# A change to a kernel

A Trainium2 kernel in Tile. Each change is traced through the code before it is run; then its result is given, and at the end why.

## The inputs

From the reference program:

~~~python
kernel_name = 'mk_flamingo_gated_d1_seqx_r4_651f52'
~~~

The reference program's inputs, by name, type and shape:

~~~text
x: float32 [8, 256, 512]
ctx_2048: float32 [8, 256, 512]
g_xattn: float32 [1]
g_ffn: float32 [1]
L0_xattn_encoding: float32 [2, 1, 1, 512, 16]
L0_xattn_Wq: float32 [256, 256]
L0_xattn_bq: float32 [256]
L0_xattn_Wk: float32 [256, 256]
L0_xattn_bk: float32 [256]
L0_xattn_Wv: float32 [256, 256]
L0_xattn_bv: float32 [256]
L0_xattn_Wm: float32 [256, 256]
L0_xattn_bm: float32 [256]
L0_ffn_gate_w: float32 [512, 8]
L0_ffn_w0: float32 [8, 512, 1024]
L0_ffn_w1: float32 [8, 512, 1024]
L0_ffn_wo: float32 [8, 1024, 512]
L0_ffn_decoder_segment_ids: int32 [4, 512]
L0_ffn_decoder_positions: int32 [4, 512]
~~~

## The kernel

This version passes the check below.

~~~python
from contextlib import ExitStack
import concourse.bass as bass
import concourse.tile as tile
from concourse import mybir
from concourse.masks import make_identity
from concourse._compat import with_exitstack
FP = mybir.dt.float32
AF = mybir.ActivationFunctionType
ALU = mybir.AluOpType
AX = mybir.AxisListType
PSUM = bass.MemoryType.PSUM
P = 128
B, C, N = 8, 256, 512
H, HD = 16, 16
HG = P // HD
NG = H // HG
SLOT = 32
NS = P // SLOT
CC = C // P
NCH = N // P
UNITS = 2 * NG
E, M = 8, 1024
DC = N // P
MC = M // P
NT = B * CC
TOK = B * C
EPS = 1e-5
CAP = 576
HALF = CAP // 2
CT = CAP // P
REST = CAP - CT * P
ROWS = -(-(CAP + -(-(TOK - CAP) // P) * P) // P) * P
ROW = N + 1 + E
NOBODY = 1 << 20
I32 = mybir.dt.int32
SGN, MASK, BQ, BQ2, BK, BK2, BM, GATES, REV, NCOLS = 0, 1, 9, 11, 13, 15, 17, 19, 21, 29
NOVER = -(-(TOK - CAP) // P)
@with_exitstack
def gated_cross_attention_moe(
    ctx: ExitStack,
    tc: tile.TileContext,
    x: bass.AP,
    kv: bass.AP,
    wq: bass.AP,
    wq2: bass.AP,
    wk: bass.AP,
    wk2: bass.AP,
    wv: bass.AP,
    wm: bass.AP,
    enc: bass.AP,
    bv: bass.AP,
    cols: bass.AP,
    gate_w: bass.AP,
    w0: bass.AP,
    w1: bass.AP,
    wo: bass.AP,
    out: bass.AP,
):
    nc = tc.nc
    const = ctx.enter_context(tc.tile_pool(name="const", bufs=1))
    keep = ctx.enter_context(tc.tile_pool(name="keep", bufs=1))
    const = ctx.enter_context(tc.tile_pool(name="const", bufs=1))
    keep = ctx.enter_context(tc.tile_pool(name="keep", bufs=1))
    xres = {}
    taken = keep.tile([P, E], FP, tag="taken", name="taken")
    ident = const.tile([P, P], FP, tag="ident", name="ident")
    make_identity(nc, ident)
    neg_half = const.tile([P, CC], FP, tag="neg_half", name="neg_half")
    nc.gpsimd.memset(neg_half, -0.5)
    col = const.tile([P, NCOLS], FP, tag="col", name="col")
    tg = const.tile([P, 2], FP, tag="tg", name="tg")
    tbm = const.tile([P, CC], FP, tag="tbm", name="tbm")
    gw = const.tile([P, DC, E], FP, tag="gw", name="gw")
    rev_w = col[:, REV : REV + E].unsqueeze(1).to_broadcast([P, CC, E])
    def steps(name, n, first, step, down=0):
        whole = const.tile([P, n], I32, tag=f"{name}_i", name=f"{name}_i")
        nc.gpsimd.iota(whole, [[step, n]], base=first, channel_multiplier=down)
        t = const.tile([P, n], FP, tag=name, name=name)
        nc.gpsimd.tensor_copy(t, whole)
        return t, whole
    base = steps("base", E, 0, ROWS)[0]
    over = steps("over", NOVER, CAP, P)[0]
    beyond = steps("beyond", E, CAP, 0, 1)[0]
    number = steps("number", NT, 0, P, 1)[1]
    base_w = base.unsqueeze(1).to_broadcast([P, CC, E])
    before = const.tile([P, P], FP, tag="before", name="before")
    nc.gpsimd.memset(before, 1.0)
    nc.gpsimd.affine_select(before, before, [[1, P]], ALU.is_gt, 0.0, base=0, channel_multiplier=-1)
    ones = const.tile([P, P], FP, tag="ones", name="ones")
    nc.gpsimd.memset(ones, 1.0)
    nc.gpsimd.memset(taken, 0.0)
    spare = const.tile([P, 2, NS], FP, tag="spare", name="spare")
    nc.gpsimd.memset(spare, 0.0)
    for par in range(2):
        nc.gpsimd.affine_select(
            spare[:, par, :],
            spare[:, par, :],
            [[-SLOT, NS]],
            ALU.not_equal,
            1.0,
            base=-HD * (1 - par),
            channel_multiplier=1,
        )
    spare_col = const.tile([P, 2], FP, tag="spare_col", name="spare_col")
    nc.vector.tensor_reduce(spare_col, spare, AX.X, ALU.add)
    half_col = const.tile([P, 2], FP, tag="half_col", name="half_col")
    dram = ctx.enter_context(tc.tile_pool(name="dram", bufs=1, space=bass.MemoryType.DRAM))
    rows = dram.tile([E * ROWS, ROW], FP, tag="rows", name="rows")
    out_rows = out.rearrange("b c n -> (b c) n")
    def layer_norm(pool, eng, dst, srcs, part=""):
        mv = pool.tile([P, CC, 2], FP, tag="mv" + part, name="mv")
        for c in range(CC):
            st = pool.tile([P, 6], FP, tag="st" + part, name="st")
            nc.vector.bn_stats(st, srcs[c])
            nc.vector.bn_aggr(mv[:, c, :], st)
        rstd = pool.tile([P, CC], FP, tag="rstd" + part, name="rstd")
        nc.gpsimd.tensor_scalar(rstd, mv[:, :, 1], EPS, None, ALU.add)
        nc.gpsimd.tensor_tensor(rstd, rstd, neg_half, ALU.pow)
        for c in range(CC):
            eng.tensor_scalar(
                dst[:, c, :N], srcs[c], mv[:, c, 0:1], rstd[:, c : c + 1], ALU.subtract, ALU.mult
            )
    w_even = ctx.enter_context(tc.tile_pool(name="w_even", bufs=1))
    def load_matrix(pool, name, src, e):
        t = pool.tile([P, src.shape[1], src.shape[3]], FP, tag=name, name=f"{name}_{e}")
        nc.sync.dma_start(out=t, in_=src[e].rearrange("c p m -> p c m"))
        return t
    w0 = w0.rearrange("e (c p) m -> e c p m", p=P)
    w1 = w1.rearrange("e (c p) m -> e c p m", p=P)
    wo = wo.rearrange("e (c p) m -> e c p m", p=P)
    firsts = []
    scatters = []
    def matrices(e, pool):
        return tuple(load_matrix(pool, *m, e) for m in (("w0", w0), ("w1", w1), ("wo", wo)))
    with ExitStack() as att:
        xp = att.enter_context(tc.tile_pool(name="att_x", bufs=3))
        wp = att.enter_context(tc.tile_pool(name="att_w", bufs=1))
        p1 = att.enter_context(tc.tile_pool(name="att_1", bufs=1))
        p2 = att.enter_context(tc.tile_pool(name="att_2", bufs=2))
        p4 = att.enter_context(tc.tile_pool(name="att_4", bufs=4))
        ps_s = att.enter_context(tc.tile_pool(name="ps_s", bufs=3, space=PSUM))
        ps_1 = att.enter_context(tc.tile_pool(name="ps_1", bufs=1, space=PSUM))
        nobody = wp.tile([P, ROW], FP, tag="nobody", name="nobody")
        nc.gpsimd.memset(nobody, 0.0)
        nc.gpsimd.memset(nobody[:, N : N + 1].bitcast(I32), NOBODY)
        vones = [
            wp.tile([P, NCH, H, 2 * HD], FP, tag=f"vones{i}", name=f"vones{i}") for i in range(2)
        ]
        for t in vones:
            nc.gpsimd.memset(t[:, :, :, HD:], 1.0)
        nms = [wp.tile([P, NCH, P], FP, tag=f"nm{par}", name=f"nm{par}") for par in range(2)]
        for t in nms:
            nc.gpsimd.memset(t, 0.0)
        def clear(e):
            at = e * ROWS
            nc.sync.dma_start(
                out=rows[at : at + CT * P, :].rearrange("(r p) c -> p r c", p=P),
                in_=nobody.unsqueeze(1).to_broadcast([P, CT, ROW]),
            )
            nc.sync.dma_start(out=rows[at + CT * P : at + CAP, :], in_=nobody[:REST, :])
        def load_x(b):
            for c in range(CC):
                t = xp.tile([P, N], FP, tag=f"x{c}", name=f"x{b}_{c}")
                nc.sync.dma_start(out=t, in_=x[b, c * P : (c + 1) * P, :])
                xres[b * CC + c] = t
        def load_ctx(b):
            t = p2.tile([P, CC, N], FP, tag="ctx", name=f"ctx{b}")
            nc.sync.dma_start(out=t, in_=kv[b].rearrange("(c p) n -> p c n", p=P))
            return t
        def weight(name, src, shape):
            t = wp.tile(shape, FP, tag=name, name=name)
            nc.sync.dma_start(out=t, in_=src)
            return t
        def square(name, src):
            return weight(name, src.rearrange("(c p) o -> p c o", p=P), [P, CC, C])
        ctxs = {}
        ctxs[0] = load_ctx(0)
        wk_s = square("wk", wk)
        load_x(0)
        nc.sync.dma_start(out=col, in_=cols)
        wq_s = square("wq", wq)
        f = weight("f", enc.rearrange("f p n -> p f n"), [P, 2, N])
        wv_s = square("wv", wv)
        bv_s = weight("bv", bv.rearrange("(g p) -> p g", p=P), [P, CC])
        wm_s = square("wm", wm)
        nc.sync.dma_start(out=gw, in_=gate_w.rearrange("(c p) e -> p c e", p=P))
        nc.scalar.activation(tg, col[:, GATES : GATES + 2], AF.Tanh)
        nc.vector.tensor_scalar(f[:, 1, :], f[:, 1, :], col[:, SGN : SGN + 1], None, ALU.mult)
        for par in range(2):
            nc.vector.tensor_reduce(
                half_col[:, par : par + 1], col[:, MASK + par : MASK + HG : 2], AX.X, ALU.add
            )
        nc.vector.tensor_scalar(half_col, half_col, float(HD**0.5), None, ALU.mult)
        def bank():
            return ps_1.tile([P, N], FP, tag="m", name="m")
        def constant_bias():
            ps = bank()
            for c in range(CC):
                for g in range(NG):
                    nc.tensor.matmul(
                        ps[:, c : c + 1],
                        lhsT=wm_s[:, g, c * P : (c + 1) * P],
                        rhs=bv_s[:, g : g + 1],
                        start=(g == 0),
                        stop=(g == NG - 1),
                    )
            nc.vector.tensor_tensor(tbm, ps[:, :CC], col[:, BM : BM + CC], ALU.add)
            nc.vector.tensor_scalar(tbm, tbm, tg[:, 0:1], None, ALU.mult)
        xns, straight, turned, qs, ks, keys = {}, {}, {}, {}, {}, {}
        qas, es, avs_, outs, ats, pays, logit = {}, {}, {}, {}, {}, {}, {}
        def query_norm(b):
            xns[b] = p1.tile([P, CC, N], FP, tag="xn", name=f"xn{b}")
            eng = nc.gpsimd if b else nc.vector
            layer_norm(p2, eng, xns[b], [xres[b * CC + c] for c in range(CC)])
        def loads(b):
            load_x(b)
            ctxs[b] = load_ctx(b)
        def turn(b, name, g):
            src, w, bias = (xns[b], wq_s, BQ) if name == "q" else (ctxs[b], wk_s, BK)
            ps = bank()
            for c in range(CC):
                nc.tensor.matmul(
                    ps,
                    lhsT=w[:, c, g * P : (g + 1) * P],
                    rhs=src[:, c, :],
                    start=(c == 0),
                    stop=(c == CC - 1),
                )
            t = p4.tile([P, N], FP, tag="straight", name="straight")
            nc.scalar.activation(t, ps, AF.Identity, bias=col[:, bias + g : bias + g + 1])
            swapped = p4.tile([P, N], FP, tag="swapped", name="swapped")
            for i in range(2):
                nc.sync.dma_start(out=swapped[i::2, :], in_=t[1 - i :: 2, :])
            straight[b, name, g], turned[b, name, g] = t, swapped
        def rotate(b, name, g):
            eng = nc.vector if (b, name, g) == (0, "k", 0) else nc.gpsimd
            t, swapped = straight.pop((b, name, g)), turned.pop((b, name, g))
            a = p1.tile([P, N], FP, tag=f"a{name}", name="a")
            eng.tensor_tensor(a, t, f[:, 0, :], ALU.mult)
            eng.tensor_tensor(swapped, swapped, f[:, 1, :], ALU.mult)
            if name == "q":
                qs[b, g] = p1.tile([P, N], FP, tag=f"q{g}", name="q")
                eng.tensor_tensor(qs[b, g], a, swapped, ALU.add)
                return
            eng.tensor_tensor(a, a, swapped, ALU.add)
            for par in range(2):
                t = p1.tile([P, N], FP, tag=f"k{g}{par}", name="k")
                eng.tensor_scalar(
                    t,
                    a,
                    half_col[:, par : par + 1],
                    spare_col[:, par : par + 1],
                    ALU.mult,
                    ALU.add,
                )
                ks[UNITS * b + 2 * g + par] = t
        def values(b, mp):
            ps = bank()
            for i in range(2):
                mc = 2 * mp + i
                for c in range(CC):
                    nc.tensor.matmul(
                        ps[:, i * C : (i + 1) * C],
                        lhsT=ctxs[b][:, c, mc * P : (mc + 1) * P],
                        rhs=wv_s[:, c, :],
                        start=(c == 0),
                        stop=(c == CC - 1),
                    )
            for i in range(2):
                nc.scalar.copy(
                    vones[b % 2][:, 2 * mp + i, :, :HD],
                    ps[:, i * C : (i + 1) * C].rearrange("p (h d) -> p h d", d=HD),
                )
        def slot(j):
            return slice(j * SLOT, (j + 1) * SLOT)
        def spare_of(u):
            return HD * (1 - u % 2)
        def scores(u, i, jp):
            q, k = qs[u // UNITS, u // 2 % 2], ks[u]
            nm = nms[u % 2]
            ps = ps_s.tile([P, 2, N], FP, tag="s", name="s")
            for j in range(2):
                sl = slot(2 * jp + j)
                nc.tensor.matmul(
                    ps[:, j, :],
                    lhsT=q[sl, i * P : (i + 1) * P],
                    rhs=k[sl, :],
                    start=True,
                    stop=True,
                )
            at = 2 * jp * SLOT + spare_of(u)
            nc.vector.tensor_reduce(
                nm[:, i, at : at + SLOT + 1 : SLOT], ps, AX.X, ALU.max, negate=True
            )
        def lower(u):
            nm = nms[u % 2]
            ps = bank()
            for i in range(NCH):
                nc.tensor.transpose(ps[:, i * P : (i + 1) * P], nm[:, i, :], ident)
            qa = p2.tile([P, N], FP, tag="qa", name="qa")
            nc.vector.tensor_tensor(qa, ps, qs[u // UNITS, u // 2 % 2], ALU.add)
            qas[u] = qa
        def exponentials(u, mc, jp):
            if (u, mc) not in es:
                es[u, mc] = p4.tile([P, NS, N], FP, tag="e", name="e")
            ps = ps_s.tile([P, 2, N], FP, tag="s", name="s")
            for j in range(2):
                sl = slot(2 * jp + j)
                nc.tensor.matmul(
                    ps[:, j, :],
                    lhsT=ks[u][sl, mc * P : (mc + 1) * P],
                    rhs=qas[u][sl, :],
                    start=True,
                    stop=True,
                )
            nc.scalar.activation(
                es[u, mc][:, 2 * jp : 2 * jp + 2, :], ps, AF.Exp, scale=float(HD**-0.5)
            )
        def attend(u, mc):
            b, g, par = u // UNITS, u // 2 % 2, u % 2
            if mc == 0:
                avs_[u] = ps_1.tile([P, N], FP, tag="av", name="av")
            e = es.pop((u, mc))
            for j in range(NS):
                nc.tensor.matmul(
                    avs_[u][slot(j), :],
                    lhsT=vones[b % 2][:, mc, g * HG + 2 * j + par, :],
                    rhs=e[:, j, :],
                    start=(mc == 0),
                    stop=(mc == NCH - 1),
                )
            if mc == NCH - 1:
                t = p1.tile([P, N], FP, tag="avs", name="avs")
                nc.scalar.copy(t, avs_[u])
                avs_[u] = t
        def normalise(u):
            b, g, par = u // UNITS, u // 2 % 2, u % 2
            t = avs_.pop(u)
            ps = bank()
            for i in range(NCH):
                nc.tensor.transpose(ps[:, i * P : (i + 1) * P], t[:, i * P : (i + 1) * P], ident)
            by = ps.rearrange("p (i j d) -> p i j d", i=NCH, d=SLOT)
            rec = p2.tile([P, NCH, NS], FP, tag="rec", name="rec")
            nc.vector.reciprocal(rec, by[:, :, :, HD])
            if par == 0:
                outs[b, g] = p2.tile([P, NCH, NS, 2, HD], FP, tag="o", name="o")
            nc.vector.tensor_tensor(
                outs[b, g][:, :, :, par, :],
                by[:, :, :, :HD],
                rec.unsqueeze(3).to_broadcast([P, NCH, NS, HD]),
                ALU.mult,
            )
        def turn_back(b, g):
            o = outs.pop((b, g))
            ps = bank()
            for i in range(NCH):
                nc.tensor.transpose(
                    ps[:, i * P : (i + 1) * P], o[:, i].rearrange("p j q d -> p (j q d)"), ident
                )
            ats[b, g] = p1.tile([P, N], FP, tag=f"at{g}", name="at")
            nc.scalar.copy(ats[b, g], ps)
        def merge(b, c):
            x_t = xres[b * CC + c]
            ps = bank()
            for g in range(NG):
                nc.tensor.matmul(
                    ps,
                    lhsT=wm_s[:, g, c * P : (c + 1) * P],
                    rhs=ats[b, g],
                    start=(g == 0),
                    stop=(g == NG - 1),
                )
            t = p2.tile([P, N], FP, tag="mrg", name="mrg")
            nc.scalar.activation(t, ps, AF.Identity, bias=tbm[:, c : c + 1], scale=tg[:, 0:1])
            (nc.vector if b == B - 1 else nc.gpsimd).tensor_tensor(x_t, x_t, t, ALU.add)
            nc.sync.dma_start(out=out[b, c * P : (c + 1) * P, :], in_=x_t)
        def token_norm(b):
            pays[b] = p1.tile([P, CC, ROW], FP, tag="pay", name="pay")
            layer_norm(p2, nc.vector, pays[b], [xres.pop(b * CC + c) for c in range(CC)], "2")
        hTs = {}
        def token_turn(b, c):
            pt = bank()
            for d in range(DC):
                nc.tensor.transpose(
                    pt[:, d * P : (d + 1) * P], pays[b][:, c, d * P : (d + 1) * P], ident
                )
            hTs[c] = p2.tile([P, DC, P], FP, tag="hT", name="hT")
            nc.scalar.copy(hTs[c], pt.rearrange("p (d t) -> p d t", d=DC))
        def small(name, shape, dtype=FP):
            return p2.tile(shape, dtype, tag=name, name=name)
        def wide(a):
            return a.unsqueeze(2).to_broadcast([P, CC, E])
        def top(name, vals):
            m = small(f"m{name}", [P, CC])
            nc.vector.tensor_reduce(m, vals, AX.X, ALU.max)
            eq = small(f"eq{name}", [P, CC, E])
            nc.vector.tensor_tensor(eq, vals, wide(m), ALU.is_equal)
            nc.vector.tensor_tensor(eq, eq, rev_w, ALU.mult)
            at_ = small(f"at{name}", [P, CC])
            nc.vector.tensor_reduce(at_, eq, AX.X, ALU.max)
            hot = small(f"hot{name}", [P, CC, E])
            nc.vector.tensor_tensor(hot, rev_w, wide(at_), ALU.is_equal)
            return m, hot
        def choose(b):
            lg = bank()
            for c in range(CC):
                hT = hTs.pop(c)
                for d in range(DC):
                    nc.tensor.matmul(
                        lg[:, c * E : (c + 1) * E],
                        lhsT=hT[:, d, :],
                        rhs=gw[:, d, :],
                        start=(d == 0),
                        stop=(d == DC - 1),
                    )
            logits = small("logits", [P, CC, E])
            nc.vector.tensor_copy(logits, lg[:, : CC * E].rearrange("p (c e) -> p c e", c=CC))
            m1, hot1 = top("1", logits)
            rest = small("rest", [P, CC, E])
            nc.vector.scalar_tensor_tensor(rest, hot1, -3.0e38, logits, ALU.mult, ALU.add)
            m2, hot2 = top("2", rest)
            r = small("r", [P, CC])
            nc.vector.tensor_tensor(r, m2, m1, ALU.subtract)
            nc.scalar.activation(r, r, AF.Exp)
            both = small("both", [P, CC, E])
            nc.vector.tensor_tensor(both, hot1, hot2, ALU.add)
            logit[b] = hot1, hot2, r, both
        def route(b):
            hot1, hot2, r, both = logit.pop(b)
            pay = pays.pop(b)
            cnt = bank()
            for c in range(CC + 1):
                for c2 in range(min(c + 1, CC)):
                    nc.tensor.matmul(
                        cnt[:, c * E : (c + 1) * E],
                        lhsT=before if c2 == c else ones,
                        rhs=both[:, c2, :],
                        start=(c2 == 0),
                        stop=(c2 == min(c, CC - 1)),
                    )
            den = small("den", [P, CC])
            nc.vector.tensor_scalar(den, r, 1.0, None, ALU.add)
            nc.vector.reciprocal(den, den)
            nc.vector.tensor_scalar(den, den, tg[:, 1:2], None, ALU.mult)
            nc.vector.tensor_tensor(r, r, den, ALU.mult)
            wts = small("wts", [P, CC, E])
            nc.vector.tensor_tensor(wts, hot1, wide(den), ALU.mult)
            wts2 = small("wts2", [P, CC, E])
            nc.vector.tensor_tensor(wts2, hot2, wide(r), ALU.mult)
            nc.vector.tensor_tensor(pay[:, :, N + 1 : ROW], wts, wts2, ALU.add)
            nc.gpsimd.tensor_copy(
                pay[:, :, N].bitcast(I32), number[:, b * CC : (b + 1) * CC]
            )
            place = small("place", [P, CC, E])
            nc.vector.tensor_tensor(
                place,
                cnt[:, : CC * E].rearrange("p (c e) -> p c e", c=CC),
                taken.unsqueeze(1).to_broadcast([P, CC, E]),
                ALU.add,
            )
            nc.vector.tensor_tensor(place, place, base_w, ALU.add)
            nc.vector.tensor_tensor(taken, cnt[:, CC * E : (CC + 1) * E], taken, ALU.add)
            for k, hot in enumerate((hot1, hot2)):
                nc.vector.tensor_tensor(hot, hot, place, ALU.mult)
                at = small(f"at_{k}", [P, CC])
                nc.vector.tensor_reduce(at, hot, AX.X, ALU.add)
                at_i = small(f"at_i{k}", [P, CC], I32)
                nc.vector.tensor_copy(at_i, at)
                for c in range(CC):
                    ins = nc.gpsimd.indirect_dma_start(
                        out=rows,
                        out_offset=bass.IndirectOffsetOnAxis(ap=at_i[:, c : c + 1], axis=0),
                        in_=pay[:, c, :],
                        in_offset=None,
                        bounds_check=E * ROWS - 1,
                        oob_is_err=False,
                    ).ins
                    tc.declare_no_dep(ins, group="scatters", reason="rows differ")
                    tc.add_to_no_dep_group("scatters", ins)
                    scatters.append(ins)
        beside = {}
        def do(step, place, fn, *args):
            beside.setdefault((step, place), []).append((fn, args))
        per_batch = UNITS * NCH
        LAG = NCH + 1
        for b in range(B):
            t = b * per_batch
            if b:
                do(t - 18, 1, loads, b)
                do(t - 14, 1, query_norm, b)
                for i, (name, g) in zip((-12, -11, -4, -3), (("k", 0), ("q", 0), ("k", 1), ("q", 1))):
                    do(t + i, 2, turn, b, name, g)
                for i, (name, g) in zip((-4, -3, 4, 5), (("k", 0), ("q", 0), ("k", 1), ("q", 1))):
                    do(t + i, 2, rotate, b, name, g)
            for mp in range(2):
                do(t + mp, 2, values, b, mp)
            for w in range(UNITS):
                u = UNITS * b + w
                s = t + w * NCH
                for mc in range(NCH):
                    do(s + LAG + 1 + mc, 1, attend, u, mc)
                do(s + NCH, 1, lower, u)
                do(s + LAG + 5, 2, normalise, u)
                if w % 2:
                    do(s + LAG + 6, 2, turn_back, b, w // 2)
            s = t + per_batch + LAG + 3
            do(s, 2, merge, b, 0)
            do(s + 1, 2, merge, b, 1)
            do(s + 2, 2, token_norm, b)
            do(s + 3, 2, token_turn, b, 0)
            if b + 1 < B:
                do(s + 6, 1, token_turn, b, 1)
                do(s + 7, 1, choose, b)
                do(s + 10, 1, route, b)
            else:
                do(s + 4, 1, token_turn, b, 1)
                do(s + 4, 2, choose, b)
                do(s + 5, 2, route, b)
        do(-4, 2, turn, 0, "k", 0)
        do(-4, 2, query_norm, 0)
        do(-4, 2, turn, 0, "q", 0)
        do(-3, 0, rotate, 0, "k", 0)
        do(-3, 0, rotate, 0, "q", 0)
        do(-3, 1, turn, 0, "k", 1)
        do(-3, 2, turn, 0, "q", 1)
        do(-1, 1, constant_bias)
        do(3, 2, rotate, 0, "k", 1)
        do(3, 2, rotate, 0, "q", 1)
        for e in range(E):
            do(2 * e, 0, clear, e)
        do(2 * per_batch, 0, lambda: firsts.append(matrices(0, w_even)))
        n_steps = B * per_batch
        with tc.manual_schedule():
            for t in range(min(k[0] for k in beside), max(k[0] for k in beside) + 1):
                for place in range(3):
                    for fn, args in beside.pop((t, place), ()):
                        fn(*args)
                    if place == 2:
                        continue
                    t2 = t - LAG
                    if 0 <= t2 < n_steps:
                        exponentials(t2 // NCH, t2 % NCH, place)
                    if 0 <= t < n_steps:
                        scores(t // NCH, t % NCH, 1 - place)
    w_odd = ctx.enter_context(tc.tile_pool(name="w_odd", bufs=1))
    fx = ctx.enter_context(tc.tile_pool(name="fx", bufs=2))
    actp = ctx.enter_context(tc.tile_pool(name="act", bufs=2))
    sgp = ctx.enter_context(tc.tile_pool(name="sg", bufs=3))
    yp = ctx.enter_context(tc.tile_pool(name="y", bufs=1))
    y_all = [yp.tile([P, N], FP, tag=f"y{i}", name=f"y{i}") for i in range(2 * (CT + 1))]
    for y in y_all:
        tc.keep_in_program_order(nc.vector.memset(y, 0.0))
    ps_x = ctx.enter_context(tc.tile_pool(name="ps_x", bufs=2, space=PSUM))
    ps_gu = ctx.enter_context(tc.tile_pool(name="ps_gu", bufs=2, space=PSUM))
    ps_o = ctx.enter_context(tc.tile_pool(name="ps_o", bufs=2, space=PSUM))
    def tokens(at, n_rows):
        n_t = -(-n_rows // P)
        xt = fx.tile([P, CT + 1, ROW], FP, tag="xt", name="xt")
        hT = fx.tile([P, DC, CAP], FP, tag="hT", name="hT")
        for j in range(n_t):
            n = min(P, n_rows - j * P)
            load = nc.sync.dma_start(out=xt[:n, j, :], in_=rows[bass.ds(at + j * P, n), :])
            for ins in scatters:
                tc.add_manual_dep(
                    load.ins,
                    ins.name,
                    mybir.DependencyInfo(mybir.DependencyClass.Sync, mybir.DependencyReason.DATA),
                    reason="rows of every token",
                )
            pt = ps_x.tile([P, DC, P], FP, tag="pt", name="pt")
            for d in range(DC):
                nc.tensor.transpose(pt[:, d, :n], xt[:n, j, d * P : (d + 1) * P], ident[:n, :n])
            nc.vector.tensor_copy(hT[:, :, j * P : j * P + n], pt[:, :, :n])
        return xt, hT
    def tokens_of(xt, n_rows):
        n_t = -(-n_rows // P)
        return [
            xt[: min(P, n_rows - j * P), j, N : N + 1].bitcast(I32) for j in range(n_t)
        ]
    def tokens_beyond(xt, e):
        valid = fx.tile([P, 1], FP, tag="valid", name="valid")
        nc.vector.tensor_scalar(valid, left[:, e : e + 1], 0.0, None, ALU.is_gt)
        number_f = fx.tile([P, 1], FP, tag="number_f", name="number_f")
        nc.vector.tensor_copy(number_f, xt[:, 0, N : N + 1].bitcast(I32))
        nc.vector.tensor_tensor(number_f, number_f, valid, ALU.mult)
        nc.vector.tensor_scalar(valid, valid, -float(NOBODY), float(NOBODY), ALU.mult, ALU.add)
        nc.vector.tensor_tensor(number_f, number_f, valid, ALU.add)
        at = fx.tile([P, 1], I32, tag="number_i", name="number_i")
        nc.vector.tensor_copy(at, number_f)
        return [at]
    def residuals(ids):
        ys = []
        for at in ids:
            n = at.shape[0]
            y = y_all.pop(0)
            y_all.append(y)
            nc.gpsimd.indirect_dma_start(
                out=y[:n, :],
                out_offset=None,
                in_=out_rows,
                in_offset=bass.IndirectOffsetOnAxis(ap=at, axis=0),
                bounds_check=TOK - 1,
                oob_is_err=False,
            )
            ys.append(y)
        return ys
    def hidden(wg, wu, hT, act, lo, n):
        for mc in range(MC):
            gu = []
            for name, w in (("g", wg), ("u", wu)):
                ps = ps_gu.tile([P, N], FP, tag=name, name=name)
                for d in range(DC):
                    nc.tensor.matmul(
                        ps[:, :n],
                        lhsT=w[:, d, mc * P : (mc + 1) * P],
                        rhs=hT[:, d, lo : lo + n],
                        start=(d == 0),
                        stop=(d == DC - 1),
                    )
                gu.append(ps)
            sg = sgp.tile([P, HALF], FP, tag="sg", name="sg")
            nc.scalar.activation(sg[:, :n], gu[0][:, :n], AF.Silu)
            nc.vector.tensor_tensor(act[:, mc, lo : lo + n], sg[:, :n], gu[1][:, :n], ALU.mult)
    def project(e, wout, act, xt, ids, ys, n_rows):
        for j, y in enumerate(ys):
            n = min(P, n_rows - j * P)
            po = ps_o.tile([P, N], FP, tag="po", name="po")
            parts = 1 if n > P // 2 else 2
            w = N // parts
            for mc in range(MC):
                for i in range(parts):
                    nc.tensor.matmul(
                        po[i * n : (i + 1) * n, :w],
                        lhsT=act[:, mc, j * P : j * P + n],
                        rhs=wout[:, mc, i * w : (i + 1) * w],
                        start=(mc == 0),
                        stop=(mc == MC - 1),
                    )
            for i in range(parts):
                part = y[:n, i * w : (i + 1) * w]
                nc.vector.scalar_tensor_tensor(
                    part, po[i * n : (i + 1) * n, :w], xt[:n, j, N + 1 + e : N + 2 + e], part, ALU.mult, ALU.add
                )
            nc.gpsimd.indirect_dma_start(
                out=out_rows,
                out_offset=bass.IndirectOffsetOnAxis(ap=ids[j], axis=0),
                in_=y[:n, :],
                in_offset=None,
                bounds_check=TOK - 1,
                oob_is_err=False,
            )
    def expert(ws_e, e, xt, hT, n_rows):
        wg, wu, wout = ws_e
        ids = tokens_of(xt, n_rows) if n_rows == CAP else tokens_beyond(xt, e)
        ys = residuals(ids)
        act = actp.tile([P, MC, CAP], FP, tag="act", name="act")
        step = HALF if n_rows == CAP else n_rows
        for lo in range(0, n_rows, step):
            hidden(wg, wu, hT, act, lo, step)
        project(e, wout, act, xt, ids, ys, n_rows)
    most = keep.tile([P, 1], FP, tag="most", name="most")
    needs = keep.tile([P, NOVER], FP, tag="needs", name="needs")
    n_over = keep.tile([P, 1], I32, tag="n_over", name="n_over")
    nc.vector.tensor_reduce(most, taken, AX.X, ALU.max)
    nc.vector.tensor_scalar(needs, over, most, None, ALU.is_lt)
    nc.vector.tensor_reduce(most, needs, AX.X, ALU.add)
    nc.vector.tensor_copy(n_over, most)
    left = keep.tile([P, E], FP, tag="left", name="left")
    nc.vector.tensor_tensor(left, taken, beyond, ALU.subtract)
    n_over_v = nc.values_load(n_over[0:1, 0:1], min_val=0, max_val=NOVER)
    with tc.For_i(0, n_over_v, 1) as j:
        for e in range(E):
            ws_e = matrices(e, w_odd)
            expert(ws_e, e, *tokens(j * P + (e * ROWS + CAP), P), P)
        nc.vector.tensor_scalar(left, left, -float(P), None, ALU.add)
    ws_next = firsts[0]
    for e in range(E):
        ws_e, at = ws_next, e * ROWS
        xt, hT = tokens(at, CAP)
        if e + 1 < E:
            ws_next = matrices(e + 1, (w_even, w_odd)[(e + 1) % 2])
        expert(ws_e, e, xt, hT, CAP)
def kernel(**inputs):
    import numpy as np
    import concourse.bacc as bacc
    from concourse.bass_utils import run_bass_kernel_spmd
    get = {k: np.asarray(v) for k, v in inputs.items()}
    pair = np.arange(HD) ^ 1
    def by_head(a):
        a = np.swapaxes(a.reshape(*a.shape[:-1], HD, H), -1, -2)
        return a.reshape(*a.shape[:-2], C), a[..., pair].reshape(*a.shape[:-2], C)
    wq, wq2 = by_head(get["L0_xattn_Wq"].T)
    wk, wk2 = by_head(get["L0_xattn_Wk"].T)
    wv, _ = by_head(get["L0_xattn_Wv"].T)
    wm = by_head(get["L0_xattn_Wm"])[0].T
    bv, _ = by_head(get["L0_xattn_bv"])
    bq, bq2 = by_head(get["L0_xattn_bq"])
    bk, bk2 = by_head(get["L0_xattn_bk"])
    enc = get["L0_xattn_encoding"].reshape(2, N, HD).transpose(0, 2, 1)
    cols = np.zeros((P, NCOLS), np.float32)
    cols[:, SGN] = np.where(np.arange(P) % 2 == 0, -1.0, 1.0)
    cols[np.arange(P), MASK + np.arange(P) // HD] = HD**-0.5
    for at, v in ((BQ, bq), (BQ2, bq2), (BK, bk), (BK2, bk2)):
        cols[:, at : at + NG] = v.reshape(NG, P).T
    cols[:, BM : BM + CC] = get["L0_xattn_bm"].reshape(CC, P).T
    cols[:, GATES] = get["g_xattn"][0]
    cols[:, GATES + 1] = get["g_ffn"][0]
    cols[:, REV : REV + E] = np.arange(E, 0, -1)
    arrays = {
        "x": get["x"],
        "kv": get["ctx_2048"],
        "wq": wq,
        "wq2": wq2,
        "wk": wk,
        "wk2": wk2,
        "wv": wv,
        "wm": wm,
        "enc": np.tile(enc, (1, HG, 1)),
        "bv": bv,
        "cols": cols,
        "gate_w": get["L0_ffn_gate_w"],
        "w0": get["L0_ffn_w0"],
        "w1": get["L0_ffn_w1"],
        "wo": get["L0_ffn_wo"],
    }
    nc = bacc.Bacc("TRN2", target_bir_lowering=False, num_devices=1)
    sent, args = {}, []
    for name, a in arrays.items():
        a = np.ascontiguousarray(a)
        sent[f"in_{name}"] = a
        args.append(
            nc.dram_tensor(
                f"in_{name}", a.shape, mybir.dt.from_np(a.dtype), kind="ExternalInput"
            ).ap()
        )
    args.append(nc.dram_tensor("out_x", (B, C, N), FP, kind="ExternalOutput").ap())
    with tile.TileContext(nc) as tc:
        gated_cross_attention_moe(tc, *args)
    r = run_bass_kernel_spmd(nc, [sent], core_ids=[0])
    return r.results[0]["out_x"]
~~~

## The check

Each version is built for the chip and then run in the instruction-level simulator with its race detector on. The run must end, and the outputs must be finite and agree with the reference within bounds. A version can fail by a data race, a semaphore race, a deadlock, NaN or inf, wrong values, a read of memory that it has not written, or a refusal by the build. The simulator fills memory that was never written with NaN and refuses most reads of bytes that still belong to an earlier tile. Tile gives a tile its slot at its first write; tiles of one tag take their slots in the order in which the code first writes them, while other ready work may be reordered; a deadlock over slots is found when the kernel is built. The race detector takes semaphore waits and drains, with what follows from them, as order. Queue order serves between TensorE's matmuls and transposes, except in the row-tile case below; on another engine it does not order a compute instruction's write after an earlier compute instruction's read, whatever the distance. It also counts as data races, when nothing orders them, two engines on one PSUM bank and 32-partition quadrant, reads included; two matmuls from different row tiles of one tiling mode into one bank and quadrant; and two Pool instructions in which different Q7 cores both read or both write the same 16 partitions, the cores being counted from each operand's start partition. A wait on an engine's compute instruction covers its earlier compute instructions. Most reads of SBUF or PSUM bytes last written under another tensor's name are refused, padding included.

## Change 1, to the kernel above

~~~diff
--- before.py
+++ after.py
@@ -107,18 +107,23 @@
     dram = ctx.enter_context(tc.tile_pool(name="dram", bufs=1, space=bass.MemoryType.DRAM))
     rows = dram.tile([E * ROWS, ROW], FP, tag="rows", name="rows")
     out_rows = out.rearrange("b c n -> (b c) n")
-    def layer_norm(pool, eng, dst, srcs, part=""):
-        mv = pool.tile([P, CC, 2], FP, tag="mv" + part, name="mv")
-        for c in range(CC):
-            st = pool.tile([P, 6], FP, tag="st" + part, name="st")
-            nc.vector.bn_stats(st, srcs[c])
-            nc.vector.bn_aggr(mv[:, c, :], st)
-        rstd = pool.tile([P, CC], FP, tag="rstd" + part, name="rstd")
-        nc.gpsimd.tensor_scalar(rstd, mv[:, :, 1], EPS, None, ALU.add)
-        nc.gpsimd.tensor_tensor(rstd, rstd, neg_half, ALU.pow)
-        for c in range(CC):
+    class Norm:
+        def __init__(self, pool, part, srcs):
+            self.srcs = srcs
+            self.mv = pool.tile([P, CC, 2], FP, tag="mv" + part, name="mv")
+            self.st = [pool.tile([P, 6], FP, tag=f"st{part}{c}", name="st") for c in range(CC)]
+            self.rstd = pool.tile([P, CC], FP, tag="rstd" + part, name="rstd")
+            self.less = pool.tile([P, CC], FP, tag="less" + part, name="less")
+        def stats(self, c):
+            nc.vector.bn_stats(self.st[c], self.srcs[c])
+            nc.vector.bn_aggr(self.mv[:, c, :], self.st[c])
+        def scales(self):
+            nc.gpsimd.tensor_scalar(self.rstd, self.mv[:, :, 1], EPS, None, ALU.add)
+            nc.gpsimd.tensor_tensor(self.rstd, self.rstd, neg_half, ALU.pow)
+            nc.gpsimd.tensor_scalar(self.less, self.mv[:, :, 0], -1.0, None, ALU.mult)
+        def apply(self, eng, dst, c):
             eng.tensor_scalar(
-                dst[:, c, :N], srcs[c], mv[:, c, 0:1], rstd[:, c : c + 1], ALU.subtract, ALU.mult
+                dst, self.srcs[c], self.less[:, c : c + 1], self.rstd[:, c : c + 1], ALU.add, ALU.mult
             )
     w_even = ctx.enter_context(tc.tile_pool(name="w_even", bufs=1))
     def load_matrix(pool, name, src, e):
@@ -208,10 +213,16 @@
             nc.vector.tensor_scalar(tbm, tbm, tg[:, 0:1], None, ALU.mult)
         xns, straight, turned, qs, ks, keys = {}, {}, {}, {}, {}, {}
         qas, es, avs_, outs, ats, pays, logit = {}, {}, {}, {}, {}, {}, {}
+        norms = {}
+        def query_stats(b, c):
+            if c == 0:
+                norms[b] = Norm(p2, "q", [xres[b * CC + c2] for c2 in range(CC)])
+            norms[b].stats(c)
         def query_norm(b):
             xns[b] = p1.tile([P, CC, N], FP, tag="xn", name=f"xn{b}")
-            eng = nc.gpsimd if b else nc.vector
-            layer_norm(p2, eng, xns[b], [xres[b * CC + c] for c in range(CC)])
+            norms[b].scales()
+            for c in range(CC):
+                norms[b].apply(nc.gpsimd if b else nc.vector, xns[b][:, c, :], c)
         def loads(b):
             load_x(b)
             ctxs[b] = load_ctx(b)
@@ -374,9 +385,16 @@
             nc.scalar.activation(t, ps, AF.Identity, bias=tbm[:, c : c + 1], scale=tg[:, 0:1])
             (nc.vector if b == B - 1 else nc.gpsimd).tensor_tensor(x_t, x_t, t, ALU.add)
             nc.sync.dma_start(out=out[b, c * P : (c + 1) * P, :], in_=x_t)
-        def token_norm(b):
-            pays[b] = p1.tile([P, CC, ROW], FP, tag="pay", name="pay")
-            layer_norm(p2, nc.vector, pays[b], [xres.pop(b * CC + c) for c in range(CC)], "2")
+        def token_stats(b, c):
+            if c == 0:
+                norms[b] = Norm(p2, "t", [xres.pop(b * CC + c2) for c2 in range(CC)])
+            norms[b].stats(c)
+            if c == CC - 1:
+                norms[b].scales()
+        def token_norm(b, c):
+            if c == 0:
+                pays[b] = p1.tile([P, CC, ROW], FP, tag="pay", name="pay")
+            norms[b].apply(nc.vector, pays[b][:, c, :N], c)
         hTs = {}
         def token_turn(b, c):
             pt = bank()
@@ -415,7 +433,9 @@
                     )
             logits = small("logits", [P, CC, E])
             nc.vector.tensor_copy(logits, lg[:, : CC * E].rearrange("p (c e) -> p c e", c=CC))
-            m1, hot1 = top("1", logits)
+            logit[b] = (logits, *top("1", logits))
+        def choose_second(b):
+            logits, m1, hot1 = logit.pop(b)
             rest = small("rest", [P, CC, E])
             nc.vector.scalar_tensor_tensor(rest, hot1, -3.0e38, logits, ALU.mult, ALU.add)
             m2, hot2 = top("2", rest)
@@ -451,6 +471,9 @@
             nc.gpsimd.tensor_copy(
                 pay[:, :, N].bitcast(I32), number[:, b * CC : (b + 1) * CC]
             )
+            logit[b] = hot1, hot2, pay, cnt
+        def send(b):
+            hot1, hot2, pay, cnt = logit.pop(b)
             place = small("place", [P, CC, E])
             nc.vector.tensor_tensor(
                 place,
@@ -486,14 +509,16 @@
         for b in range(B):
             t = b * per_batch
             if b:
-                do(t - 18, 1, loads, b)
-                do(t - 14, 1, query_norm, b)
+                do(t - 19, 1, loads, b)
+                for c in range(CC):
+                    do(t - 17, 1 + c, query_stats, b, c)
+                do(t - 17, 2, query_norm, b)
                 for i, (name, g) in zip((-12, -11, -4, -3), (("k", 0), ("q", 0), ("k", 1), ("q", 1))):
                     do(t + i, 2, turn, b, name, g)
                 for i, (name, g) in zip((-4, -3, 4, 5), (("k", 0), ("q", 0), ("k", 1), ("q", 1))):
                     do(t + i, 2, rotate, b, name, g)
             for mp in range(2):
-                do(t + mp, 2, values, b, mp)
+                do(t + mp + (0 if b else 2), 2, values, b, mp)
             for w in range(UNITS):
                 u = UNITS * b + w
                 s = t + w * NCH
@@ -506,26 +531,27 @@
             s = t + per_batch + LAG + 3
             do(s, 2, merge, b, 0)
             do(s + 1, 2, merge, b, 1)
-            do(s + 2, 2, token_norm, b)
-            do(s + 3, 2, token_turn, b, 0)
-            if b + 1 < B:
-                do(s + 6, 1, token_turn, b, 1)
-                do(s + 7, 1, choose, b)
-                do(s + 10, 1, route, b)
-            else:
-                do(s + 4, 1, token_turn, b, 1)
-                do(s + 4, 2, choose, b)
-                do(s + 5, 2, route, b)
+            for c in range(CC):
+                do(s + 2, 1 + c, token_stats, b, c)
+                do(s + 3, 1 + c, token_norm, b, c)
+                do(s + 5 + c, 1, token_turn, b, c)
+            rest = (11, 2), (12, 1), (13, 1), (14, 1)
+            if b + 1 == B:
+                rest = ((7, 1),) * 4
+            for at, fn in zip(rest, (choose, choose_second, route, send)):
+                do(s + at[0], at[1], fn, b)
         do(-4, 2, turn, 0, "k", 0)
+        for c in range(CC):
+            do(-4, 2, query_stats, 0, c)
         do(-4, 2, query_norm, 0)
         do(-4, 2, turn, 0, "q", 0)
         do(-3, 0, rotate, 0, "k", 0)
         do(-3, 0, rotate, 0, "q", 0)
-        do(-3, 1, turn, 0, "k", 1)
-        do(-3, 2, turn, 0, "q", 1)
-        do(-1, 1, constant_bias)
+        do(0, 2, turn, 0, "k", 1)
+        do(1, 2, turn, 0, "q", 1)
         do(3, 2, rotate, 0, "k", 1)
         do(3, 2, rotate, 0, "q", 1)
+        do(7, 2, constant_bias)
         for e in range(E):
             do(2 * e, 0, clear, e)
         do(2 * per_batch, 0, lambda: firsts.append(matrices(0, w_even)))
~~~

### Trace

1. Hunks in order.
 - `layer_norm` becomes class `Norm`: `stats`, `scales`, `apply`. New p2 tags are `mvq/t`, `stq0/1`, `stt0/1`, `rstdq/t`, `lessq/t`; the apply now adds `less` instead of subtracting the mean.
 - `query_stats` is added; `query_norm` keeps tag `xn` (p1, one slot).
 - `token_norm` is split into `token_stats` and a per-c `token_norm`, with tag `pay` (p1, one slot).
 - `choose` is split, and `choose_second` takes `logits, m1, hot1` through `logit[b]`.
 - `route` is split, and `send` takes `hot1, hot2, pay, cnt`; `cnt` is a `bank()` tile (ps_1 tag `m`, one slot).
 - Schedule: loads go to t-19, query stats and norm to t-17, values of batch 0 to steps 2 and 3; the token chain moves to s+2..s+14, and the last batch has its chain tail at s+7.
 - Batch 0: `turn(0,"k",1)` goes to step 0, `turn(0,"q",1)` to step 1, `constant_bias` to step 7.

2. Constants: UNITS = 4, NCH = 4, so `per_batch` = 16, LAG = 5, t_b = 16b and s_b = 16b + 24. Each step runs place 0, then exponentials and scores, place 1, then exponentials and scores, then place 2.

3. Operands of `Norm`. Is (x + (-mean)) * rstd legal and equal? `less` is written on Pool from `mv[:, :, 0]`, and `scales` precedes `apply` for both kinds. Both scalars are fp32 [P,1] columns in SBUF. Query `scales` reads both columns of `mv` after both `query_stats`: for b≥1 they are at (t-17, 1) and (t-17, 2), and the latter is registered before `query_norm`. For batch 0 the list at (-4, 2) is turn k, stats 0, stats 1, norm, turn q. Every byte read has a writer under its own name. Closed.

4. `norms[b]` serves both query and token norms. Does one overwrite the other too early? The query use ends at 16b-17, or -4 for batch 0; the token object appears at 16b+26. No overlap.

5. x slots: three per tag. `loads(b+3)` is at 16b+29; the last reader of batch b's x is `token_norm(b,1)` at s_b+3 = 16b+27, place 2. It precedes the load. ctx has two slots: `loads(b+2)` falls at 16b+13, and the last reader is `values(b,1)` at 16b+1, or step 3 for batch 0. Also in order.

6. `xn` has one slot. For b≥2, `query_norm(b)` at t_b-17 = t_{b-1}-1 follows `turn(b-1,"q",1)` at t_{b-1}-3. For b = 1, `query_norm(1)` stands at step -1, place 2, while `do(1, 2, turn, 0, "q", 1)` still reads `xns[0]` at step 1. The first write of xn1 is thus written ahead of the last read of xn0, in a single slot. Does this close a cycle between engines? Pool would stop at the xn1 apply until TensorE finishes `turn(0,"q",1)`. TensorE before that does scores of u=0, whose q and k come from rotates issued at step -3, and `turn(0,"k",1)`, evacuated by ScalarE. None needs Pool work after the apply. With independent queues this inversion drains; if slots must be granted in one total written order it already sticks. The printed lines do not define `manual_schedule` that finely, so it stays a possible fault.

7. `pay`: `token_norm(b,0)` at s_b+3 rewrites the slot, and `send(b-1)` ran at s_{b-1}+14 = s_b-2. For the last batch the gap is the same. `hTs` is written at s+5 and s+6 and consumed at s+11 (s+7 for b=7). `logits`, `hot1`, `r` and `both` have two slots and a 16-step period. All close.

8. `cnt`. `route(b)` runs at s_b+13, place 1, does `cnt = bank()` and fills it on TensorE. `send(b)` runs at s_b+14, place 1, and reads it in the `place` add and in `nc.vector.tensor_tensor(taken, cnt[...], taken, ALU.add)`. Does another `bank()` fall between? For b = 0, s = 24, so route is at (37,1) and send at (38,1). In `turn`, offsets are (-12, -11, -4, -3); for b = 3, t = 48, and `("q", 0)` at -11 gives step 37, place 2. `turn(3,"q",0)` begins with `ps = bank()` and two matmuls into it. It stands exactly between route and send.

9. Consequence. Tag `m` is in `ps_1` with `bufs=1`, so the turn tile needs the slot of `cnt`, which frees only after `send(0)` on VectorE. On TensorE, written order after that turn is step 38, place 0: `exponentials(33...)`, then `scores(38 // 4, 38 % 4, 1)`, i.e. u=9, i=2. On VectorE, that scores call's `tensor_reduce` over its `ps` comes before `send(0)` at place 1 of step 38.

10. The loop: the turn matmul waits for VectorE's reads of `cnt`; those stand behind the step-38 reduce; that reduce waits for the scores matmuls; these stand behind the turn matmul on TensorE. Could the queues pass each other? TensorE keeps MATMULs in program order and VectorE is strict FIFO, by the Trainium skill's TensorE page. The one escape is Tile moving the scores ahead of the turn when it builds. The code wraps this in `with tc.manual_schedule():`, whose purpose is to hold the written order, so the escape is unlikely.

11. Was this held open before? The old `route` filled and read `cnt` within one call, so no other `bank()` could be first written between. In the new code, the same placement recurs for b = 0..4, since `turn(b+3)` exists for b+3 < 8. For b = 7 all four calls are at (s+7, 1), back to back, and close.

12. Remaining places. `values(0, ·)` at steps 2 and 3 precede the first `attend` at step 6. `straight` has four slots: k0, q0, k1, q1 of batch 0, with the first two popped at -3 and the next turn at step 4. `rotate(0,·,1)` at step 3 follows its turns at 0 and 1. `constant_bias` at step 7 precedes the first merge at 24. The added p2 tiles are a few small ones, so no space sum is needed.

13. Weighing: the `cnt` inversion of steps 8 to 10 closes a cycle between TensorE and VectorE under the written order, over the one slot of `m`. The `xn` inversion of step 6 comes earlier in the code and is the same class, though it need not close by itself. No wrong value or race appears ahead of them. The forecast is a deadlock over slots, found at build; a pass would need the scheduler to reorder within an engine.

Verdict before the run: it deadlocks (chance of passing: 10 in 100).

### Result

The version deadlocked.

~~~text
DeadlockException: Deadlock detected!
Tile w0_2_6938 (needed by I-6939, InstDMACopy from kernel.py::131) is waiting for a slot of tag 'w0' of pool 'w_even' (bufs=1); all of that tag's slots are held by w0_0_1253.
Tile w1_2_6940 (needed by I-6941, InstDMACopy from kernel.py::131) is waiting for a slot of tag 'w1' of pool 'w_even' (bufs=1); all of that tag's slots are held by w1_0_1255.
Tile wo_2_6942 (needed by I-6943, InstDMACopy from kernel.py::131) is waiting for a slot of tag 'wo' of pool 'w_even' (bufs=1); all of that tag's slots are held by wo_0_1257.
Tile m_1501 (needed by I-1502, InstMatmult from kernel.py::233) is waiting for a slot of tag 'm' (without tag= or offset=, a tile's tag is its name) of pool 'ps_1' (bufs=1); all of that tag's slots are held by m_1465.
If the tiles on a line above must be live at the same time, raise bufs= for their tag or give some of them another tag.
  line 763, in kernel: with tile.TileContext(nc) as tc:
~~~

## Trying a fix

Steps 8 to 10 found this fault: `m_1501`, wanted by the matmul I-1502 at line 233 in `turn`, waits for `m_1465`, which fits `cnt` of `route(0)`. The `w_even` lines likely follow from it. All reads of `cnt` belong inside `route`.

~~~diff
--- before.py
+++ after.py
@@ -472,7 +472,4 @@
                 pay[:, :, N].bitcast(I32), number[:, b * CC : (b + 1) * CC]
             )
-            logit[b] = hot1, hot2, pay, cnt
-        def send(b):
-            hot1, hot2, pay, cnt = logit.pop(b)
             place = small("place", [P, CC, E])
             nc.vector.tensor_tensor(
@@ -484,4 +481,7 @@
             nc.vector.tensor_tensor(place, place, base_w, ALU.add)
             nc.vector.tensor_tensor(taken, cnt[:, CC * E : (CC + 1) * E], taken, ALU.add)
+            logit[b] = hot1, hot2, pay, place
+        def send(b):
+            hot1, hot2, pay, place = logit.pop(b)
             for k, hot in enumerate((hot1, hot2)):
                 nc.vector.tensor_tensor(hot, hot, place, ALU.mult)
~~~

Both reads of `cnt` now stand in `route`, before any later `bank()`, so the one slot of `m` is free for `turn`. `place` crosses to `send` in SBUF, in a tag with two slots and a 16-step period, and no tile is added. The `xn` inversion of step 6 is absent from the message and should drain. A race or value fault hidden behind the build remains the main risk. Chance of passing: 87 in 100.

The patched version passed the check.

The run confirms the repair: the patched version builds and passes the check, though it was not run on a chip. It cures the fault, since no tile of tag `m` is read across the split any more. It gives up a little of that split: the `place` and `taken` adds run with `route`. The forecast's "16-step period" fails for the last batch: `route(6)` is at step 133 and `route(7)` at 143, still after `send(6)` at 134.

## Why change 1 failed

The rule comes from the code and the message: with `bufs=1`, the last reader of one tile must be reachable before the first write of the next tile of that tag. Before the change, one call of `route` both filled and read `cnt`, so no other `bank()` could be written between, and no read of it stood behind later work in the queues.

On a chip. The build stops while the instructions are being ordered, so no program exists and nothing reaches a chip.

The trace in hindsight. The forecast was right. Step 8 decided it, by placing `turn(3,"q",0)` between route and send; steps 9 and 10 closed the cycle. The numbers 37, 38, 24 and 48 recount, and b = 0..4 in step 11 follows from 16(b+3)-11 = 16b+37. The 16-step period in step 7 shortens before the last batch: `choose(6)` is at step 131 and `choose(7)` at 143, which does no harm with two slots.

Steps 6 and 10 rested on a guess about `manual_schedule`, which is not printed. The result supports step 10's view that the scores are not moved ahead of the turn. Step 10 is wrong to call that the one escape: the two reads of `cnt` in `send(0)` need nothing from the step-38 reduce, so moving them ahead of it on VectorE would also have opened the loop. Step 6's doubt is settled: the patched version still has `query_norm(1)` written at step -1 before `turn(0,"q",1)` at step 1 over the one `xn` slot, and it builds, so that inversion drains.

To carry over. When one function is split into two scheduled steps and a tile of a one-slot tag crosses the split, list every other first write of that tag placed between the two steps, and check whether the late readers wait, directly or through other engines, for work that the fixed order puts behind that write.
